# A change to a kernel

A Trainium2 kernel in raw Bass. Each change is traced through the code before it is run; then its result is given, and at the end why.

## The inputs

From the reference program:

~~~python
kernel_name = 'mk_xattn_ffn_d2_seqx_r8_8f30dc'
~~~

The reference program's inputs, by name, type and shape:

~~~text
x: float32 [8, 128, 512]
ctx_4096: float32 [8, 128, 512]
mask_Bx1x4096_ff1: float32 [8, 1, 512]
mask_1x1xSxS2_ff0: float32 [1, 1, 128, 128]
L0_xattn_Wq: float32 [64, 128]
L0_xattn_bq: float32 [64]
L0_xattn_Wk: float32 [64, 128]
L0_xattn_bk: float32 [64]
L0_xattn_Wv: float32 [64, 128]
L0_xattn_bv: float32 [64]
L0_xattn_Wo: float32 [128, 64]
L0_xattn_bo: float32 [128]
L0_ffn_w_gate: float32 [1376, 512]
L0_ffn_w_up: float32 [1376, 512]
L0_ffn_w_down: float32 [512, 1376]
L1_xattn_Wq: float32 [4096, 512]
L1_xattn_Wk: float32 [1024, 512]
L1_xattn_Wv: float32 [1024, 512]
L1_xattn_Wo: float32 [512, 4096]
L1_xattn_q_norm_w: float32 [128]
L1_xattn_k_norm_w: float32 [128]
L1_ffn_w12: float32 [1024, 512]
L1_ffn_b12: float32 [1024]
L1_ffn_w3: float32 [512, 512]
L1_ffn_b3: float32 [512]
~~~

## The kernel

This version passes the check below. Parts that the changes do not touch are left out, as marked.

~~~python
from contextlib import ExitStack
import concourse.bass as bass
from concourse import mybir
F32 = mybir.dt.float32
FR = mybir.dt.float32r
ACT = mybir.ActivationFunctionType
ALU = mybir.AluOpType
AX_X = mybir.AxisListType.X
P = 128
NB = 8
D = 512
KC = D // P
TOK = NB * P
HALF = TOK // 2
EPS = 1e-5
# ... lines 16 to 20 left out
KVH, GROUP, HD = 8, 4, 128
INTER = 1376
CH0 = (INTER + P - 1) // P
CH1 = D // P
def wait(eng, sem, value):
    if isinstance(value, int) and value <= 0:
        return
    eng.wait_ge(sem, value)
def build(nc, A, out):
    with ExitStack() as ctx:
# ... lines 31 to 34 left out
        ps = ctx.enter_context(nc.psum_tensor("ps", [P, 8, 512], F32))
# ... lines 36 to 38 left out
        ident = g_("ident", [P, P])
        ones_col = g_("ones_col", [P, 1])
        neghalf = g_("neghalf", [P, NB * 4])
        stats = g_("stats", [P, NB, 6])
        meanvar = g_("meanvar", [P, NB, 2])
        vareps = g_("vareps", [P, NB])
        rstd = g_("rstd", [P, NB])
        kT_dram = nc.dram_tensor("kT_scratch", (KVH, HD, TOK), F32, kind="Internal").ap()
        v_dram = nc.dram_tensor("v_scratch", (KVH, P, NB, HD), F32, kind="Internal").ap()
        with ExitStack() as l0:
# ... lines 49 to 93 left out
            gel_hi = a_("gel_hi", [E0, 2, 512], FR)
            gel_lo = a_("gel_lo", [E0, 2, 512], FR)
            delta0 = work0[:, 0].rearrange("p a s n -> p a (s n)")[:, 0:2]
        rest = ctx.enter_context(ExitStack())
# ... lines 98 to 114 stand in the diff
        pT_hi = r_("pT_hi", [P, 2, GROUP * P], FR)
        pT_lo = r_("pT_lo", [P, 2, GROUP * P], FR)
        mask1 = r_("mask1", [P, P])
        qvar = r_("qvar", [P, 4, GROUP])
        rq = r_("rq", [P, 2, 4, GROUP])
        negmax = r_("negmax", [P, NB, GROUP])
        psum1 = r_("psum1", [P, NB, GROUP])
        rden1 = r_("rden1", [P, NB, GROUP])
        b12 = r_("b12", [P, 2, CH1])
# ... lines 124 to 131 stand in the diff
        with ExitStack() as ff:
            t_ = alloc(ff)
            ffn_hi = t_("ffn_hi", [P, 2, 3 * D], FR)
            ffn_lo = t_("ffn_lo", [P, 2, 3 * D], FR)
            silu = t_("silu", [P, 2, 512])
            gated = t_("gated", [P, 2, 512])
            gT_hi = t_("gT_hi", [P, 2, 512], FR)
            gT_lo = t_("gT_lo", [P, 2, 512], FR)
        names = """const_in x_in kvw_in0 kvw_in1 ctxT_in ctx_in mask_in maskb_ready maskb_in0 maskb_in1 kT_written v_written
            const_ready ident_zero ident_ready col_ready wst_hi_ready wst_lo_ready kvw_hi_ready kvw_lo_ready
            factor_ready stat_step l0_rstd_ready xn_ready xh_ready xl_ready th_ready tl_ready vaug_ready
            k_done k_copied ksum_ready krstd_step knorm_ready stack_done neghi_ready stack_ready v0_done
            v0_ready v_done v_copied kT_done kT_copied
# ... lines 145 to 154 stand in the diff
        FF = [{n: sem(f"ffn{i}_{n}") for n in (
# ... lines 156 to 161 stand in the diff
        def _(sp):
            for dst, src in ((wst_stage[:], A["wst"]), (stack_col[:, 0:6], A["stack_col"]), (wv0[:], A["wv0"]),
# ... lines 164 to 167 left out
            sp.dma_start(x[:], A["x"].rearrange("b p s -> p b s")).then_inc(S["x_in"], 16)
# ... lines 169 to 200 left out
            def ffn_load(i, c, slot):
                sp.wait_ge(FF[i]["wlo_ready"], c - 1)
                sp.dma_start(ffn_stage[:, slot], A[f"ffn{i}"][bass.ds(c, 1)].rearrange("a p n -> p (a n)"))\
                  .then_inc(FF[i][f"w_in{slot}"], 16)
            ffn_load(0, 2, 0)
            sp.wait_ge(S["x0_ready"], NB)
            sp.dma_start(mask1[:], A["mask1"]).then_inc(S["att_const_in"], 16)
            sp.dma_start(b12[:], A["b12"]).then_inc(S["att_const_in"], 16)
            sp.dma_start(b3[:], A["b3"].partition_broadcast(P)).then_inc(S["att_const_in"], 16)
            sp.wait_ge(S["kT_written"], 16 * NB)
            sp.wait_ge(S["v_written"], 16 * NB)
            def att_load(g):
# ... lines 213 to 220 stand in the diff
                sp.dma_start(wo_stage[:], A["wo"][bass.ds(g, 1)].rearrange("a p h n -> p (a h) n"))\
                  .then_inc(S["wo_in"], 16)
            att_load(0)
            with sp.Fori(3, CH0 - 1, 2) as c:
# ... lines 225 to 228 left out
            sp.wait_ge(FF[0]["wlo_ready"], CH0)
            for c in range(2):
                sp.dma_start(ffn_stage[:, c], A["ffn1"][c]).then_inc(FF[1][f"w_in{c}"], 16)
# ... lines 232 to 238 stand in the diff
        def _(pool):
            V = nc.gpsimd
            V.memset(ident[:], 0.0).then_inc(S["ident_zero"], 1)
            V.memset(neghalf[:], -0.5).then_inc(S["const_ready"], 1)
# ... lines 243 to 248 left out
            V.tensor_tensor(wst_lo[:], wst_stage[:], wst_hi[:].bitcast(F32), ALU.subtract).then_inc(S["wst_lo_ready"], 1)
            pool.wait_ge(S["const_ready"], 2)
            pool.wait_ge(S["stat_step"], 17)
            V.tensor_tensor(rstd[:], vareps[:], neghalf[:, 0:NB], ALU.pow).then_inc(S["l0_rstd_ready"], 1)
# ... lines 253 to 260 left out
            V.tensor_tensor(wkv_lo[:, 0], kv_stage, wkv_hi[:, 0].bitcast(F32), ALU.subtract).then_inc(S["kvw_lo_ready"], 1)
            pool.wait_ge(S["kvw_hi_ready"], 2)
            V.tensor_tensor(wkv_lo[:, 1], kv_stage, wkv_hi[:, 1].bitcast(F32), ALU.subtract).then_inc(S["kvw_lo_ready"], 1)
            def l0_step(b, last=False):
                pool.wait_ge(S["krstd_step"], 2 * b + 1)
                V.tensor_tensor(krstd[:], kvar[:], neghalf[:, 0:KVH], ALU.pow).then_inc(S["krstd_step"], 1)
                pool.wait_ge(S["krstd_step"], 2 * b + 2)
                wait(pool, S["kT_done"], 2 * b)
# ... lines 269 to 271 left out
                    lows(b + 1)
            l0_step(0)
# ... lines 274 to 282 stand in the diff
                 .then_inc(FF[i]["wlo_ready"], 1)
            def ffn(i, n):
                for c in range(2):
                    ffn_low(i, c, c)
                if n > 4:
                    with pool.Fori(2, n - 1, 2) as c:
                        ffn_low(i, c, 0)
                        ffn_low(i, c + 1, 1)
                    ffn_low(i, n - 1, 0)
# ... lines 292 to 298 stand in the diff
                V.tensor_tensor(lo[:], stage[:], hi[:].bitcast(F32), ALU.subtract).then_inc(S[f"{name}_lo_ready"], 1)
            def q_rstd(g, half):
                pool.wait_ge(S["qvar_ready"], 2 * g + half + 1)
                V.tensor_tensor(rq[:, half], qvar[:], neghalf[:].rearrange("p (a b) -> p a b", b=GROUP)[:, 0:4],
                                ALU.pow).then_inc(S["rq_ready"], 1)
            def normalise(g, b):
                pool.wait_ge(S["rden_ready"], NB * g + b + 1)
                V.tensor_tensor(prob[:, b % 4], prob[:, b % 4],
# ... lines 307 to 313 stand in the diff
                    normalise(g, b)
                low("wo", wo_lo, wo_stage, wo_hi, g)
                q_rstd(g, 1)
                if not last:
                    low("wq", wq_lo, wq_stage, wq_hi, g + 1)
# ... lines 319 to 329 stand in the diff
            def copy(o, i):
                return nc.scalar.activation(o, i, ACT.Copy)
            act.wait_ge(S["const_in"], 16 * 8)
            copy(wst_hi[:], wst_stage[:]).then_inc(S["wst_hi_ready"], 1)
            copy(mask_sel[:], mask_sel_s[:]).then_inc(S["wst_hi_ready"], 1)
            copy(wo0_hi[:], wo0_stage[:]).then_inc(S["wo0_split"], 1)
            act.wait_ge(S["ctxT_in"], 16)
            copy(ctxT_hi[:], ctxT_stage[:]).then_inc(S["th_ready"], 1)
            act.wait_ge(S["xn_ready"], 1)
            copy(xn0_hi[:], xn0[:]).then_inc(S["xh_ready"], 1)
            act.wait_ge(S["kvw_in0"], 16)
            copy(wkv_hi[:, 0], kv_stage).then_inc(S["kvw_hi_ready"], 1)
# ... lines 342 to 396 left out
            for b in range(NB):
# ... lines 398 to 400 left out
                nc.scalar.activation(gel[:, b % 2], ps[0:E0, b % 2], ACT.Gelu).then_inc(S["gelu_ready"], 1)
                act.wait_ge(S["gelu_ready"], b + 1)
                if b >= 2:
                    act.wait_ge(S["wo0_done"], b - 1)
                copy(gel_hi[:, b % 2], gel[:, b % 2]).then_inc(S["gelhi_ready"], 1)
# ... lines 406 to 412 stand in the diff
                wait(act, FF[i]["down_done"], NB * (c - 1))
                copy(ffn_hi[:, slot], ffn_stage[:, slot]).then_inc(FF[i]["whi_ready"], 1)
            def ffn_act(i, c, slot, prefetch):
                for half in range(2):
                    act.wait_ge(FF[i]["gu_done"], 2 * c + half + 1)
                    wait(act, FF[i]["gated_ready"], 2 * c + half - 1)
                    bias = b12[:, 0, c:c + 1] if i == 1 else 0.0
                    nc.scalar.activation(silu[:, half], ps[:, half], ACT.Silu, bias=bias)\
                      .then_inc(FF[i]["silu_ready"], 1)
                    act.wait_ge(FF[i]["gated_ready"], 2 * c + half + 1)
                    wait(act, FF[i]["down_done"], NB * (c - 1) + 4 + 4 * half)
                    copy(gT_hi[:, half], gated[:, half]).then_inc(FF[i]["ghi_ready"], 1)
                    if half == 0 and prefetch:
                        ffn_high(i, c + 1, 1 - slot)
            def ffn(i, n):
                ffn_high(i, 0, 0)
                ffn_act(i, 0, 0, True)
                if n > 4:
                    with act.Fori(1, n - 2, 2) as c:
                        ffn_act(i, c, 1, True)
                        ffn_act(i, c + 1, 0, True)
                    ffn_act(i, n - 2, 1, True)
                    ffn_act(i, n - 1, 0, False)
                else:
                    for c in range(1, n):
                        ffn_act(i, c, c % 2, c < n - 1)
            act.wait_ge(S["kT_written"], 16 * NB)
            act.wait_ge(S["v_written"], 16 * NB)
            ln(0)
            ffn(0, CH0)
            def high(name, hi, stage, g):
                act.wait_ge(S[f"{name}_in"], 16 * (g + 1))
                copy(hi[:], stage[:]).then_inc(S[f"{name}_hi_ready"], 1)
            def q_out(g, half, h):
                n = 8 * g + 4 * half + h
# ... lines 448 to 456 stand in the diff
                    e = nc.scalar.activation(prob[:, b % 4, h], prob[:, b % 4, h], ACT.Exp,
                                             bias=negmax[:, b, h:h + 1], accum_out=psum1[:, b, h:h + 1])
                e.then_inc(S["exp_ready"], 1)
            def p_part(g, b):
# ... lines 461 to 501 stand in the diff
            att_step(0, first=True)
# ... lines 503 to 508 stand in the diff
                    o_high(KVH - 1, 3 + j)
            o_high(KVH - 1, 7)
            ln(2)
            ffn(1, CH1)
        @block.vector
        def _(dve):
            V = nc.vector
# ... lines 516 to 518 left out
            V.tensor_tensor(stack_col[:, 6:10].rearrange("p (a b) -> p a b", b=2),
# ... lines 520 to 536 stand in the diff
                                meanvar[:, bass.ds(b, 1), 0:1].rearrange("p a s -> p (a s)"),
                                rstd[:, bass.ds(b, 1)], ALU.subtract, ALU.mult).then_inc(S["xn_ready"], 1)
# ... lines 539 to 542 left out
                wait(dve, S["stack_done"], 4 * b)
                V.tensor_scalar(mask_bias[:], mask_step[:], MASKED, None, ALU.add).then_inc(S["maskb_ready"], 1)
# ... lines 545 to 548 left out
            V.tensor_tensor(wo0_lo[:], wo0_stage[:], wo0_hi[:].bitcast(F32), ALU.subtract).then_inc(S["wo0_split"], 1)
# ... lines 550 to 608 left out
            def add0(b):
                dve.wait_ge(S["wo0_done"], b + 1)
                dve.wait_ge(S[f"maskb_in{b % 2}"], 16 * (b // 2 + 1))
                V.scalar_tensor_tensor(delta0[:, b % 2], ps[:, 2 + b % 2], bo0[:], mask_b[:, b % 2],
                                       ALU.add, ALU.mult).then_inc(S["delta0_ready"], 1)
                dve.wait_ge(S["delta0_ready"], b + 1)
                V.tensor_tensor(x[:, b], x[:, b], delta0[:, b % 2], ALU.add).then_inc(S["x0_ready"], 1)
            gel_low(0)
            for b in range(NB):
# ... lines 618 to 637 stand in the diff
                dve.wait_ge(FF[i]["silu_ready"], 2 * c + half + 1)
                bias = b12[:, 1, c:c + 1] if i == 1 else 0.0
                wait(dve, FF[i]["glo_ready"], 2 * c + half - 1)
                V.scalar_tensor_tensor(gated[:, half], ps[:, 2 + half], bias, silu[:, half], ALU.add, ALU.mult)\
                 .then_inc(FF[i]["gated_ready"], 1)
# ... lines 643 to 674 stand in the diff
                V.tensor_scalar(qvar[:], ps[:, 7, 0:16].rearrange("p (b h) -> p b h", b=4), 1.0 / HD, EPS,
                                ALU.mult, ALU.add).then_inc(S["qvar_ready"], 1)
            def soft(g, b):
                n = 8 * g + b
                dve.wait_ge(S["s_done"], n + 1)
                dve.wait_ge(S["rq_ready"], 2 * g + b // 4 + 1)
                wait(dve, S["t_done"], n - 3)
# ... lines 682 to 688 left out
            def denominators(g, b):
                n = 8 * g + b
                dve.wait_ge(S["exp_ready"], n + 1)
                V.reciprocal(rden1[:, b], psum1[:, b]).then_inc(S["rden_ready"], 1)
# ... lines 693 to 699 stand in the diff
                dve.wait_ge(S["ohi_ready"], n + 1)
                V.tensor_tensor(oT_lo[:, b % 4], ps[:, 5].rearrange("p (h n) -> p h n", h=GROUP),
                                oT_hi[:, b % 4].bitcast(F32), ALU.subtract).then_inc(S["olo_ready"], 1)
            def x_add(g, t):
                n = 8 * g + t
                dve.wait_ge(S["wo_done"], n + 1)
# ... lines 706 to 757 stand in the diff
            def three(o, w_hi, w_lo, m_hi, m_lo, start, stop):
                T.matmul(o, w_hi, m_hi, start=start, stop=False)
                T.matmul(o, w_hi, m_lo, start=False, stop=False)
                return T.matmul(o, w_lo, m_hi, start=False, stop=stop)
            def project(o, w, bank, done):
# ... lines 763 to 765 left out
                last.then_inc(S[done], 1)
            def scores(pair, q):
                wait(pe, S["sub0_ready"], pair)
# ... lines 769 to 776 left out
            def spread(pair, q, bank):
# ... lines 778 to 784 left out
                def times_v(r):
                    pe.wait_ge(S[("t0_by_act", "t0_by_dve")[r % 2]], 2 * pair + r // 2 + 1)
                    for s in range(4):
                        head, patch = 4 * (s // 2) + r, s % 2
                        last = T.matmul(pv[:, patch, head], pT0[:, r, s], v_aug[:, 2 * q + patch, head],
                                        start=True, stop=True)
                    return last
# ... lines 792 to 863 left out
            for b in range(NB):
                if b + 1 < NB:
                    turn_o(b + 1)
                pe.wait_ge(S["gello_ready"], b + 1)
# ... lines 868 to 881 stand in the diff
                    for k in range(KC):
                        cols = slice(u * D + k * P, u * D + (k + 1) * P)
# ... lines 884 to 890 stand in the diff
                    wait(pe, FF[i]["x_added"], NB * c + t - 3)
                    toks = slice((t % 4) * P, (t % 4 + 1) * P)
# ... lines 893 to 916 stand in the diff
                if h == 0:
                    wait(pe, S["qvar_ready"], 2 * g + half)
                for b in range(4):
                    last = T.matmul(ps[:, 7, 4 * b + h:4 * b + h + 1], q_sq[:, h, b * P:(b + 1) * P], ones_col[:],
                                    start=True, stop=True)
                last.then_inc(S["ss_done"], 1)
# ... lines 923 to 943 stand in the diff
                if b == 0:
                    pe.wait_ge(S["v_lo_ready"], g + 1)
                pe.wait_ge(S["ptlo_ready"], n + 1)
                wait(pe, S["olo_ready"], n)
                three(ps[:, 5], v_hi[:, b], v_lo[:, b], pT_hi[:, b % 2], pT_lo[:, b % 2], True, True)\
                    .then_inc(S["pv_done"], 1)
            def output(g, t, after_output=False):
                n = 8 * g + t
                if t == 0:
# ... lines 953 to 959 stand in the diff
                    last = three(ps[:, t % 2], oT_hi[:, t % 4, h], oT_lo[:, t % 4, h], wo_hi[:, h], wo_lo[:, h],
                                 h == 0, h == GROUP - 1)
                last.then_inc(S["wo_done"], 1)
# ... lines 963 to 981 stand in the diff
                    if j >= 1:
                        square_sums(g, 1, j - 1)
# ... lines 984 to 1024 stand in the diff
    import concourse.bacc as _bacc
# ... lines 1026 to 1049 left out
    def ffn(gate, up, down):
        n = -(-gate.shape[0] // P)
        o = np.zeros((n, P, 3 * D), np.float32)
        for u, w in enumerate((gate, up)):
            full = np.zeros((n * P, D), np.float32)
            full[:w.shape[0]] = w
            o[:, :, u * D:(u + 1) * D] = full.reshape(n, P, KC, P).transpose(0, 3, 2, 1).reshape(n, P, D)
        full = np.zeros((n * P, D), np.float32)
        full[:down.shape[1]] = down.T
        o[:, :, 2 * D:] = full.reshape(n, P, D)
        return o
# ... lines 1061 to 1095 left out
~~~

## The check

Each version is built for the chip and then run in the instruction-level simulator with its race detector on. The run must end, and the outputs must be finite and agree with the reference within bounds. A version can fail by a data race, a semaphore race, a deadlock, NaN or inf, wrong values, a read of memory that it has not written, or a refusal by the build. The simulator fills memory that was never written with NaN and refuses most reads of bytes that still belong to an earlier tile.

## Change 1, to the kernel above

~~~diff
--- before.py
+++ after.py
@@ -98,17 +98,15 @@
         r_ = alloc(rest)
         hT_hi = r_("hT_hi", [P, KC, TOK], FR)
         hT_lo = r_("hT_lo", [P, KC, TOK], FR)
-        xn = r_("xn", [P, 2, D])
+        xn = r_("xn", [P, 4, D])
         wq_stage = r_("wq_stage", [P, GROUP, KC, P])
         wo_stage = r_("wo_stage", [P, GROUP, D])
-        kT_stage = r_("kT_stage", [P, TOK])
+        kT = r_("kT", [P, TOK])
         v_stage = r_("v_stage", [P, NB, HD])
         wq_hi = r_("wq_hi", [P, GROUP, KC, P], FR)
         wq_lo = r_("wq_lo", [P, GROUP, KC, P], FR)
         wo_hi = r_("wo_hi", [P, GROUP, D], FR)
         wo_lo = r_("wo_lo", [P, GROUP, D], FR)
-        kT_hi = r_("kT_hi", [P, TOK], FR)
-        kT_lo = r_("kT_lo", [P, TOK], FR)
         v_hi = r_("v_hi", [P, NB, HD], FR)
         v_lo = r_("v_lo", [P, NB, HD], FR)
         prob = r_("prob", [P, 4, GROUP, P])
@@ -124,8 +122,7 @@
         b3 = r_("b3", [P, D])
         with ExitStack() as att:
             t_ = alloc(att)
-            qT_hi = t_("qT_hi", [P, GROUP, HALF], FR)
-            qT_lo = t_("qT_lo", [P, GROUP, HALF], FR)
+            qT = t_("qT", [P, GROUP, HALF])
             q_sq = t_("q_sq", [P, GROUP, HALF])
             oT_hi = t_("oT_hi", [P, 4, GROUP, P], FR)
             oT_lo = t_("oT_lo", [P, 4, GROUP, P], FR)
@@ -145,10 +142,10 @@
             s0_done max0_ready sub0_ready exp0_ready t0_done t0_by_act t0_by_dve pv0_done rden0_ready o0_ready
             oT0_done gelu_ready gelhi_ready gello_ready wo0_done delta0_ready x0_ready wo0_split
             wq_in wo_in kT_in v_in att_const_in out_written
-            wq_hi_ready wq_lo_ready wo_hi_ready wo_lo_ready kT_hi_ready kT_lo_ready v_hi_ready v_lo_ready
-            q_done sq_ready qhi_ready qlo_ready ss_done qvar_ready rq_step rq_ready
+            wq_hi_ready wq_lo_ready wo_hi_ready wo_lo_ready v_hi_ready v_lo_ready
+            q_done sq_ready q_copied ss_done qvar_ready rq_step rq_ready
             s_done masked_ready negmax_ready exp_ready rden_ready pn_ready
-            t_done pthi_ready ptlo_ready pv_done ohi_ready olo_ready wo_done x_added""".split()
+            t_done pthi_ready ptlo_ready pv_done ohi_ready olo_ready wo_done x_added result_ready""".split()
         S = {n: sem(n) for n in names}
         LN = [{n: sem(f"ln{i}_{n}") for n in ("step", "rstd_ready", "xn_ready", "t_done", "hi_ready", "lo_ready")}
               for i in range(3)]
@@ -156,6 +153,8 @@
             "w_in0", "w_in1", "whi_ready", "wlo_ready", "gu_done", "silu_ready", "gated_ready", "ghi_ready",
             "glo_ready", "down_done", "x_added")} for i in range(2)]
         A_BANK, B_BANK = 6, 7
+        T_BANKS = 4, 6
+        LN_BANKS = (((1, 3), (1, 3)), ((2, 3), (2, 3)), ((2, 3), (1, 3)))
         scores0 = ps[:, 0:4, :].rearrange("p a (s n) -> p a s n", s=4)
         block = ctx.enter_context(nc.Block())
         @block.sync
@@ -213,8 +212,8 @@
                 wait(sp, S["wq_lo_ready"], g)
                 sp.dma_start(wq_stage[:], A["wq"][bass.ds(g, 1)].rearrange("a p h k n -> p (a h) k n"))\
                   .then_inc(S["wq_in"], 16)
-                wait(sp, S["kT_lo_ready"], g)
-                sp.dma_start(kT_stage[:], kT_dram[bass.ds(g, 1)].rearrange("a p n -> p (a n)")).then_inc(S["kT_in"], 16)
+                wait(sp, S["s_done"], 8 * g)
+                sp.dma_start(kT[:], kT_dram[bass.ds(g, 1)].rearrange("a p n -> p (a n)")).then_inc(S["kT_in"], 16)
                 wait(sp, S["v_lo_ready"], g)
                 sp.dma_start(v_stage[:], v_dram[bass.ds(g, 1)].rearrange("a p b d -> p (a b) d")).then_inc(S["v_in"], 16)
                 wait(sp, S["wo_lo_ready"], g)
@@ -232,7 +231,7 @@
             for c in range(2, CH1):
                 ffn_load(1, c, c % 2)
             for t in range(NB):
-                sp.wait_ge(FF[1]["x_added"], NB * (CH1 - 1) + t + 1)
+                sp.wait_ge(S["result_ready"], t + 1)
                 sp.dma_start(out[t], x[:, t]).then_inc(S["out_written"], 16)
             sp.wait_ge(S["out_written"], 16 * NB)
         @block.gpsimd
@@ -274,9 +273,11 @@
             with pool.Fori(1, NB - 1) as b:
                 l0_step(b)
             l0_step(NB - 1, last=True)
-            def ln_rstd(i):
-                pool.wait_ge(LN[i]["step"], 17)
-                V.tensor_tensor(rstd[:], vareps[:], neghalf[:, 0:NB], ALU.pow).then_inc(LN[i]["rstd_ready"], 1)
+            def ln_rstd(i, half):
+                pool.wait_ge(LN[i]["step"], 9 * half + 9)
+                tiles = slice(4 * half, 4 * half + 4)
+                V.tensor_tensor(rstd[:, tiles], vareps[:, tiles], neghalf[:, tiles], ALU.pow)\
+                 .then_inc(LN[i]["rstd_ready"], 1)
             def ffn_low(i, c, slot):
                 pool.wait_ge(FF[i]["whi_ready"], c + 1)
                 V.tensor_tensor(ffn_lo[:, slot], ffn_stage[:, slot], ffn_hi[:, slot].bitcast(F32), ALU.subtract)\
@@ -292,7 +293,8 @@
                 else:
                     for c in range(2, n):
                         ffn_low(i, c, c % 2)
-            ln_rstd(0)
+            ln_rstd(0, 0)
+            ln_rstd(0, 1)
             ffn(0, CH0)
             def low(name, lo, stage, hi, g):
                 pool.wait_ge(S[f"{name}_hi_ready"], g + 1)
@@ -307,7 +309,6 @@
                                 rden1[:, b].unsqueeze(2).broadcast_to([P, GROUP, P]), ALU.mult)\
                  .then_inc(S["pn_ready"], 1)
             def att_step(g, last=False):
-                low("kT", kT_lo, kT_stage, kT_hi, g)
                 q_rstd(g, 0)
                 low("v", v_lo, v_stage, v_hi, g)
                 for b in range(4):
@@ -319,11 +320,13 @@
                 for b in range(4, 8):
                     normalise(g, b)
             low("wq", wq_lo, wq_stage, wq_hi, 0)
-            ln_rstd(1)
+            ln_rstd(1, 0)
+            ln_rstd(1, 1)
             with pool.Fori(0, KVH - 1) as g:
                 att_step(g)
             att_step(KVH - 1, last=True)
-            ln_rstd(2)
+            ln_rstd(2, 0)
+            ln_rstd(2, 1)
             ffn(1, CH1)
         @block.scalar
         def _(act):
@@ -406,7 +409,8 @@
             def ln(i):
                 for t in range(NB):
                     act.wait_ge(LN[i]["t_done"], t + 1)
-                    copy(hT_hi[:, :, t * P:(t + 1) * P], ps[:, t % 2].rearrange("p (k n) -> p k n", k=KC))\
+                    copy(hT_hi[:, :, t * P:(t + 1) * P],
+                         ps[:, LN_BANKS[i][t // 4][t % 2]].rearrange("p (k n) -> p k n", k=KC))\
                         .then_inc(LN[i]["hi_ready"], 1)
             def ffn_high(i, c, slot):
                 act.wait_ge(FF[i][f"w_in{slot}"], 8 * c + (8 if slot else 16))
@@ -448,9 +452,6 @@
                 act.wait_ge(S["q_done"], n + 1)
                 wait(act, S["ss_done"], n - 3)
                 nc.scalar.activation(q_sq[:, h], ps[:, h % 2], ACT.Square).then_inc(S["sq_ready"], 1)
-                if h == 0:
-                    wait(act, S["s_done"], 8 * g + 4 * half)
-                copy(qT_hi[:, h], ps[:, h % 2]).then_inc(S["qhi_ready"], 1)
             def exps(g, b):
                 act.wait_ge(S["negmax_ready"], 8 * g + b + 1)
                 for h in range(GROUP):
@@ -461,41 +462,41 @@
                 n = 8 * g + b
                 act.wait_ge(S["t_done"], n + 1)
                 wait(act, S["pv_done"], n - 1)
-                copy(pT_hi[:, b % 2], ps[:, 4]).then_inc(S["pthi_ready"], 1)
+                copy(pT_hi[:, b % 2], ps[:, T_BANKS[b % 2]]).then_inc(S["pthi_ready"], 1)
             def o_high(g, b):
                 n = 8 * g + b
                 act.wait_ge(S["pv_done"], n + 1)
                 wait(act, S["wo_done"], n - 3)
                 copy(oT_hi[:, b % 4], ps[:, 5].rearrange("p (h n) -> p h n", h=GROUP)).then_inc(S["ohi_ready"], 1)
             def att_step(g, first=False, last=False):
-                if first:
-                    high("kT", kT_hi, kT_stage, g)
                 for j in range(4):
                     q_out(g, 0, j)
                     if not first:
+                        if j == 0:
+                            exps(g - 1, 7)
                         p_part(g - 1, 4 + j)
-                        if j == 0:
-                            high("kT", kT_hi, kT_stage, g)
-                        else:
+                        if j >= 1:
                             o_high(g - 1, 3 + j)
                 if not first:
                     o_high(g - 1, 7)
                 high("v", v_hi, v_stage, g)
-                for j in range(4):
+                for j in range(3):
                     exps(g, j)
                 if not first:
                     act.wait_ge(S["wo_done"], 8 * g)
                 high("wo", wo_hi, wo_stage, g)
                 for j in range(4):
                     q_out(g, 1, j)
+                    if j == 0:
+                        exps(g, 3)
                     p_part(g, j)
                     if j >= 1:
                         o_high(g, j - 1)
-                o_high(g, 3)
                 if not last:
                     act.wait_ge(S["q_done"], 8 * g + 8)
                     high("wq", wq_hi, wq_stage, g + 1)
-                for j in range(4, 8):
+                o_high(g, 3)
+                for j in range(4, 7):
                     exps(g, j)
             high("wq", wq_hi, wq_stage, 0)
             ln(1)
@@ -503,6 +504,7 @@
             with act.Fori(1, KVH - 1) as g:
                 att_step(g)
             att_step(KVH - 1, last=True)
+            exps(KVH - 1, 7)
             for j in range(4):
                 p_part(KVH - 1, 4 + j)
                 if j >= 1:
@@ -520,17 +522,19 @@
                             stack_col[:, 0:4].rearrange("p (a b) -> p a b", b=2),
                             stack_col[:, 4:6].unsqueeze(1).broadcast_to([P, 2, 2]), ALU.mult)\
              .then_inc(S["col_ready"], 1)
-            def layer_stats(s, before):
-                for t in range(NB):
-                    before(t)
-                    V.bn_stats(stats[:, t], x[:, t]).then_inc(s, 1)
-                for t in range(NB):
-                    dve.wait_ge(s, t + 1)
-                    a = V.bn_aggr(meanvar[:, t], stats[:, t])
-                    a.then_inc(s, 1)
-                dve.wait_ge(s, 2 * NB)
-                V.tensor_scalar(vareps[:], meanvar[:, :, 1], EPS, None, ALU.add).then_inc(s, 1)
-            layer_stats(S["stat_step"], lambda t: dve.wait_ge(S["x_in"], 16) if t == 0 else None)
+            def tile_stats(s, t):
+                V.bn_stats(stats[:, t], x[:, t]).then_inc(s, 1)
+            def variances(s, tiles, done):
+                for n, t in enumerate(tiles):
+                    dve.wait_ge(s, done + n + 1)
+                    V.bn_aggr(meanvar[:, t], stats[:, t]).then_inc(s, 1)
+                dve.wait_ge(s, done + 2 * len(tiles))
+                V.tensor_scalar(vareps[:, tiles[0]:tiles[-1] + 1], meanvar[:, tiles[0]:tiles[-1] + 1, 1], EPS, None,
+                                ALU.add).then_inc(s, 1)
+            dve.wait_ge(S["x_in"], 16)
+            for t in range(NB):
+                tile_stats(S["stat_step"], t)
+            variances(S["stat_step"], range(NB), 0)
             def normal0(b):
                 wait(dve, S["xl_ready"], b)
                 V.tensor_scalar(xn0[:], x[:, bass.ds(b, 1)].rearrange("p a s -> p (a s)"),
@@ -618,20 +622,23 @@
                 if b + 1 < NB:
                     gel_low(b + 1)
                 add0(b)
-            def ln(i, before):
-                layer_stats(LN[i]["step"], before)
-                dve.wait_ge(LN[i]["rstd_ready"], 1)
-                def xn_tile(t):
-                    if t >= 2:
-                        dve.wait_ge(LN[i]["t_done"], t - 1)
-                    V.tensor_scalar(xn[:, t % 2], x[:, t], meanvar[:, t, 0:1], rstd[:, t:t + 1],
+            def ln_stat(i, t, sem_x, added):
+                dve.wait_ge(sem_x, added)
+                tile_stats(LN[i]["step"], t)
+            def ln_var(i, half):
+                variances(LN[i]["step"], range(4 * half, 4 * half + 4), 9 * half)
+            def ln_normal(i, half):
+                dve.wait_ge(LN[i]["rstd_ready"], half + 1)
+                for t in range(4 * half, 4 * half + 4):
+                    if half:
+                        dve.wait_ge(LN[i]["t_done"], t - 3)
+                    V.tensor_scalar(xn[:, t % 4], x[:, t], meanvar[:, t, 0:1], rstd[:, t:t + 1],
                                     ALU.subtract, ALU.mult).then_inc(LN[i]["xn_ready"], 1)
-                xn_tile(0)
-                for t in range(NB):
-                    if t + 1 < NB:
-                        xn_tile(t + 1)
+            def ln_low(i, half):
+                for t in range(4 * half, 4 * half + 4):
                     dve.wait_ge(LN[i]["hi_ready"], t + 1)
-                    V.tensor_tensor(hT_lo[:, :, t * P:(t + 1) * P], ps[:, t % 2].rearrange("p (k n) -> p k n", k=KC),
+                    V.tensor_tensor(hT_lo[:, :, t * P:(t + 1) * P],
+                                    ps[:, LN_BANKS[i][half][t % 2]].rearrange("p (k n) -> p k n", k=KC),
                                     hT_hi[:, :, t * P:(t + 1) * P].bitcast(F32), ALU.subtract)\
                      .then_inc(LN[i]["lo_ready"], 1)
             def ffn_gate(i, c, half):
@@ -643,32 +650,57 @@
                 dve.wait_ge(FF[i]["ghi_ready"], 2 * c + half + 1)
                 V.tensor_tensor(gT_lo[:, half], gated[:, half], gT_hi[:, half].bitcast(F32), ALU.subtract)\
                  .then_inc(FF[i]["glo_ready"], 1)
-            def ffn_add(i, c, half):
+            def ffn_add(i, c, half, after=lambda t: None):
                 for t in range(4 * half, 4 * half + 4):
                     dve.wait_ge(FF[i]["down_done"], NB * c + t + 1)
                     V.tensor_tensor(x[:, t], x[:, t], ps[:, 4 + t % 4], ALU.add).then_inc(FF[i]["x_added"], 1)
-            def ffn_step(i, c, first=False):
-                ffn_gate(i, c, 0)
-                if not first:
+                for t in range(4 * half, 4 * half + 4):
+                    after(t)
+            def ffn(i, n, ln_next=None):
+                ln_normal(2 * i, 1)
+                ln_low(2 * i, 1)
+                ffn_gate(i, 0, 0)
+                ffn_gate(i, 0, 1)
+                ffn_add(i, 0, 0)
+                def step(c):
+                    ffn_gate(i, c, 0)
                     ffn_add(i, c - 1, 1)
-                ffn_gate(i, c, 1)
-                ffn_add(i, c, 0)
-            def ffn(i, n):
-                ffn_step(i, 0, first=True)
+                    ffn_gate(i, c, 1)
+                    ffn_add(i, c, 0)
                 if n > 4:
-                    with dve.Fori(1, n) as c:
-                        ffn_step(i, c)
+                    with dve.Fori(1, n - 1) as c:
+                        step(c)
                 else:
-                    for c in range(1, n):
-                        ffn_step(i, c)
-                ffn_add(i, n - 1, 1)
-            ln(0, lambda t: dve.wait_ge(S["x0_ready"], t + 1))
-            ffn(0, CH0)
-            def q_low(g, half, h):
+                    for c in range(1, n - 1):
+                        step(c)
+                def stat(t):
+                    if ln_next is not None:
+                        ln_stat(ln_next, t, FF[i]["x_added"], NB * (n - 1) + t + 1)
+                ffn_gate(i, n - 1, 0)
+                ffn_add(i, n - 2, 1)
+                ffn_add(i, n - 1, 0, stat)
+                if ln_next is not None:
+                    ln_var(ln_next, 0)
+                ffn_gate(i, n - 1, 1)
+                if ln_next is not None:
+                    ln_normal(ln_next, 0)
+                ffn_add(i, n - 1, 1, stat)
+                if ln_next is not None:
+                    ln_var(ln_next, 1)
+                    ln_low(ln_next, 0)
+            for half in range(2):
+                for t in range(4 * half, 4 * half + 4):
+                    ln_stat(0, t, S["x0_ready"], t + 1)
+                ln_var(0, half)
+            ln_normal(0, 0)
+            ln_low(0, 0)
+            ffn(0, CH0, ln_next=1)
+            def q_copy(g, half, h):
                 n = 8 * g + 4 * half + h
-                dve.wait_ge(S["qhi_ready"], n + 1)
-                V.tensor_tensor(qT_lo[:, h], ps[:, h % 2], qT_hi[:, h].bitcast(F32), ALU.subtract)\
-                 .then_inc(S["qlo_ready"], 1)
+                dve.wait_ge(S["sq_ready"], n + 1)
+                if h == 0:
+                    wait(dve, S["s_done"], 8 * g + 4 * half)
+                V.tensor_copy(qT[:, h], ps[:, h % 2]).then_inc(S["q_copied"], 1)
             def q_var(g, half):
                 dve.wait_ge(S["ss_done"], 8 * g + 4 * half + 4)
                 wait(dve, S["rq_ready"], 2 * g + half)
@@ -693,7 +725,7 @@
             def p_part(g, b):
                 n = 8 * g + b
                 dve.wait_ge(S["pthi_ready"], n + 1)
-                V.tensor_tensor(pT_lo[:, b % 2], ps[:, 4], pT_hi[:, b % 2].bitcast(F32), ALU.subtract)\
+                V.tensor_tensor(pT_lo[:, b % 2], ps[:, T_BANKS[b % 2]], pT_hi[:, b % 2].bitcast(F32), ALU.subtract)\
                  .then_inc(S["ptlo_ready"], 1)
             def o_low(g, b):
                 n = 8 * g + b
@@ -706,52 +738,71 @@
                 V.tensor_tensor(x[:, t], x[:, t], ps[:, t % 2], ALU.add).then_inc(S["x_added"], 1)
             def att_step(g, first=False):
                 for j in range(4):
-                    q_low(g, 0, j)
+                    if first:
+                        ln_one(4 + j)
+                    q_copy(g, 0, j)
                     if not first:
+                        if j == 0:
+                            denominators(g - 1, 7)
                         p_part(g - 1, 4 + j)
                         if j >= 1:
                             o_low(g - 1, 3 + j)
-                if not first:
-                    o_low(g - 1, 7)
                 for j in range(4):
                     if not first:
                         x_add(g - 1, 4 + j)
+                        if j == 0:
+                            o_low(g - 1, 7)
                     if j == 0:
                         q_var(g, 0)
                     soft(g, j)
                     if j >= 1:
                         denominators(g, j - 1)
-                denominators(g, 3)
                 for j in range(4):
-                    q_low(g, 1, j)
+                    q_copy(g, 1, j)
+                    if j == 0:
+                        denominators(g, 3)
                     p_part(g, j)
                     if j >= 1:
                         o_low(g, j - 1)
-                o_low(g, 3)
                 for j in range(4):
                     x_add(g, j)
                     if j == 0:
+                        o_low(g, 3)
                         q_var(g, 1)
                     soft(g, 4 + j)
                     if j >= 1:
                         denominators(g, 4 + j - 1)
-                denominators(g, 7)
-            ln(1, lambda t: dve.wait_ge(FF[0]["x_added"], NB * (CH0 - 1) + t + 1))
+            def ln_one(t):
+                dve.wait_ge(LN[1]["hi_ready"], t + 1)
+                V.tensor_tensor(hT_lo[:, :, t * P:(t + 1) * P],
+                                ps[:, LN_BANKS[1][1][t % 2]].rearrange("p (k n) -> p k n", k=KC),
+                                hT_hi[:, :, t * P:(t + 1) * P].bitcast(F32), ALU.subtract)\
+                 .then_inc(LN[1]["lo_ready"], 1)
+            ln_normal(1, 1)
             dve.wait_ge(S["att_const_in"], 48)
             att_step(0, first=True)
             with dve.Fori(1, KVH) as g:
                 att_step(g)
+            denominators(KVH - 1, 7)
             for j in range(4):
                 p_part(KVH - 1, 4 + j)
                 if j >= 1:
                     o_low(KVH - 1, 3 + j)
+                ln_stat(2, j, S["x_added"], NB * (KVH - 1) + j + 1)
+            ln_var(2, 0)
             o_low(KVH - 1, 7)
+            x_add(KVH - 1, 4)
+            ln_normal(2, 0)
+            for j in range(1, 4):
+                x_add(KVH - 1, 4 + j)
             for j in range(4):
-                x_add(KVH - 1, 4 + j)
-            ln(2, lambda t: dve.wait_ge(S["x_added"], NB * (KVH - 1) + t + 1))
-            V.tensor_tensor(x[:], x[:], b3[:].unsqueeze(1).broadcast_to([P, NB, D]), ALU.add).then_inc(S["stat_step"], 1)
-            dve.wait_ge(S["stat_step"], 18)
+                ln_stat(2, 4 + j, S["x_added"], NB * (KVH - 1) + 5 + j)
+            ln_var(2, 1)
+            ln_low(2, 0)
             ffn(1, CH1)
+            for t in range(NB):
+                dve.wait_ge(FF[1]["x_added"], NB * (CH1 - 1) + t + 1)
+                V.tensor_tensor(x[:, t], x[:, t], b3[:], ALU.add).then_inc(S["result_ready"], 1)
         @block.tensor
         def _(pe):
             T = nc.tensor
@@ -868,14 +919,14 @@
                 wait(pe, S["delta0_ready"], b - 1)
                 three(ps[:, 2 + b % 2], wo0_hi[:], wo0_lo[:], gel_hi[:, b % 2], gel_lo[:, b % 2], True, True)\
                     .then_inc(S["wo0_done"], 1)
-            def ln(i):
-                for t in range(NB):
-                    pe.wait_ge(LN[i]["xn_ready"], t + 1)
-                    wait(pe, LN[i]["lo_ready"], t - 1)
-                    for k in range(KC):
-                        last = T.transpose(ps[:, t % 2, k * P:(k + 1) * P], xn[:, t % 2, k * P:(k + 1) * P], ident[:])
-                    last.then_inc(LN[i]["t_done"], 1)
-            def gate_up(i, c, slot, half):
+            def ln_turn(i, t):
+                pe.wait_ge(LN[i]["xn_ready"], t + 1)
+                wait(pe, LN[i]["lo_ready"], t - 1)
+                bank = LN_BANKS[i][t // 4][t % 2]
+                for k in range(KC):
+                    last = T.transpose(ps[:, bank, k * P:(k + 1) * P], xn[:, t % 4, k * P:(k + 1) * P], ident[:])
+                last.then_inc(LN[i]["t_done"], 1)
+            def gate_up(i, c, slot, half, between=lambda u: None):
                 pe.wait_ge(FF[i]["wlo_ready"], c + 1)
                 wait(pe, FF[i]["gated_ready"], 2 * c + half - 1)
                 for u, bank in ((0, half), (1, 2 + half)):
@@ -884,7 +935,9 @@
                         toks = slice(half * HALF, (half + 1) * HALF)
                         last = three(ps[:, bank], ffn_hi[:, slot, cols], ffn_lo[:, slot, cols],
                                      hT_hi[:, k, toks], hT_lo[:, k, toks], k == 0, k == KC - 1)
-                last.then_inc(FF[i]["gu_done"], 1)
+                    if u == 1:
+                        last.then_inc(FF[i]["gu_done"], 1)
+                    between(u)
             def down(i, c, slot, half):
                 pe.wait_ge(FF[i]["glo_ready"], 2 * c + half + 1)
                 for t in range(4 * half, 4 * half + 4):
@@ -893,24 +946,36 @@
                     three(ps[:, 4 + t % 4], gT_hi[:, half, toks], gT_lo[:, half, toks],
                           ffn_hi[:, slot, 2 * D:], ffn_lo[:, slot, 2 * D:], True, True)\
                         .then_inc(FF[i]["down_done"], 1)
-            def ffn_step(i, c, slot, first=False):
-                gate_up(i, c, slot, 0)
-                if not first:
+            def ffn(i, n):
+                for t in range(4):
+                    ln_turn(2 * i, t)
+                pe.wait_ge(LN[2 * i]["lo_ready"], 4)
+                def turn_two(u):
+                    ln_turn(2 * i, 4 + 2 * u)
+                    ln_turn(2 * i, 5 + 2 * u)
+                gate_up(i, 0, 0, 0, turn_two)
+                pe.wait_ge(LN[2 * i]["lo_ready"], NB)
+                gate_up(i, 0, 0, 1)
+                down(i, 0, 0, 0)
+                def step(c, slot):
+                    gate_up(i, c, slot, 0)
                     down(i, c - 1, 1 - slot, 1)
-                gate_up(i, c, slot, 1)
-                down(i, c, slot, 0)
-            def ffn(i, n):
-                pe.wait_ge(LN[i * 2]["lo_ready"], NB)
-                ffn_step(i, 0, 0, first=True)
+                    gate_up(i, c, slot, 1)
+                    down(i, c, slot, 0)
                 if n > 4:
-                    with pe.Fori(1, n, 2) as c:
-                        ffn_step(i, c, 1)
-                        ffn_step(i, c + 1, 0)
+                    with pe.Fori(1, n - 2, 2) as c:
+                        step(c, 1)
+                        step(c + 1, 0)
+                    step(n - 2, 1)
                 else:
-                    for c in range(1, n):
-                        ffn_step(i, c, c % 2)
-                down(i, n - 1, (n - 1) % 2, 1)
-            ln(0)
+                    for c in range(1, n - 1):
+                        step(c, c % 2)
+                slot = (n - 1) % 2
+                gate_up(i, n - 1, slot, 0)
+                down(i, n - 2, 1 - slot, 1)
+                down(i, n - 1, slot, 0)
+                gate_up(i, n - 1, slot, 1)
+                down(i, n - 1, slot, 1)
             ffn(0, CH0)
             def square_sums(g, half, h):
                 pe.wait_ge(S["sq_ready"], 8 * g + 4 * half + h + 1)
@@ -923,21 +988,20 @@
             def score(g, b):
                 n = 8 * g + b
                 if b == 0:
-                    pe.wait_ge(S["kT_lo_ready"], g + 1)
+                    pe.wait_ge(S["kT_in"], 16 * (g + 1))
                 if b % 4 == 0:
-                    pe.wait_ge(S["qlo_ready"], n + 4)
+                    pe.wait_ge(S["q_copied"], n + 4)
                 wait(pe, S["masked_ready"], n - 1)
                 for h in range(GROUP):
                     q, k = slice((b % 4) * P, (b % 4 + 1) * P), slice(b * P, (b + 1) * P)
-                    last = three(ps[:, 2 + b % 2, h * P:(h + 1) * P], qT_hi[:, h, q], qT_lo[:, h, q],
-                                 kT_hi[:, k], kT_lo[:, k], True, True)
+                    last = T.matmul(ps[:, 2 + b % 2, h * P:(h + 1) * P], qT[:, h, q], kT[:, k], start=True, stop=True)
                 last.then_inc(S["s_done"], 1)
             def turn_p(g, b):
                 n = 8 * g + b
                 pe.wait_ge(S["pn_ready"], n + 1)
-                wait(pe, S["ptlo_ready"], n)
+                wait(pe, S["ptlo_ready"], n - 1)
                 for h in range(GROUP):
-                    last = T.transpose(ps[:, 4, h * P:(h + 1) * P], prob[:, b % 4, h], ident[:])
+                    last = T.transpose(ps[:, T_BANKS[b % 2], h * P:(h + 1) * P], prob[:, b % 4, h], ident[:])
                 last.then_inc(S["t_done"], 1)
             def times_v(g, b):
                 n = 8 * g + b
@@ -953,7 +1017,7 @@
                     pe.wait_ge(S["wo_lo_ready"], g + 1)
                 pe.wait_ge(S["olo_ready"], n + 1)
                 if t % 4 < 2 and not after_output:
-                    pe.wait_ge(S["qlo_ready"], 8 * g + (7 if t < 4 else 11) + t % 4)
+                    pe.wait_ge(S["q_copied"], 8 * g + (7 if t < 4 else 11) + t % 4)
                 else:
                     pe.wait_ge(S["x_added"], n - 1)
                 for h in range(GROUP):
@@ -963,19 +1027,23 @@
             def att_step(g, first=False):
                 for j in range(4):
                     queries_after(g, 0, j, first)
+                    if first:
+                        ln_turn(1, 4 + j)
                     if j >= 1:
                         square_sums(g, 0, j - 1)
                     if not first:
                         turn_p(g - 1, 4 + j)
                         if j >= 1:
                             times_v(g - 1, 3 + j)
-                if not first:
-                    times_v(g - 1, 7)
                 for j in range(4):
                     if not first:
                         output(g - 1, 4 + j)
+                        if j == 0:
+                            times_v(g - 1, 7)
                     if j == 0:
                         square_sums(g, 0, 3)
+                        if first:
+                            pe.wait_ge(LN[1]["lo_ready"], NB)
                     score(g, j)
                 for j in range(4):
                     queries_after(g, 1, j, first)
@@ -984,41 +1052,40 @@
                     turn_p(g, j)
                     if j >= 1:
                         times_v(g, j - 1)
-                times_v(g, 3)
                 for j in range(4):
                     output(g, j)
                     if j == 0:
+                        times_v(g, 3)
                         square_sums(g, 1, 3)
                     score(g, 4 + j)
             def queries_after(g, half, h, first):
                 n = 8 * g + 4 * half + h
                 pe.wait_ge(S["wq_lo_ready"], g + 1)
                 if h >= 2:
-                    pe.wait_ge(S["qlo_ready"], n - 1)
+                    pe.wait_ge(S["q_copied"], n - 1)
                 elif half == 0 and not first:
                     pe.wait_ge(S["x_added"], 8 * g - 5 + h)
                 elif half == 1 and not first:
                     pe.wait_ge(S["x_added"], 8 * g - 1 + h)
                 elif half == 1:
-                    pe.wait_ge(S["qlo_ready"], 3 + h)
+                    pe.wait_ge(S["q_copied"], 3 + h)
                 for k in range(KC):
                     toks = slice(half * HALF, (half + 1) * HALF)
                     last = three(ps[:, h % 2], wq_hi[:, h, k], wq_lo[:, h, k], hT_hi[:, k, toks], hT_lo[:, k, toks],
                                  k == 0, k == KC - 1)
                 last.then_inc(S["q_done"], 1)
-            ln(1)
-            pe.wait_ge(LN[1]["lo_ready"], NB)
+            for t in range(4):
+                ln_turn(1, t)
+            pe.wait_ge(LN[1]["lo_ready"], 4)
             att_step(0, first=True)
             with pe.Fori(1, KVH) as g:
                 att_step(g)
+            turn_p(KVH - 1, 4)
             for j in range(4):
-                turn_p(KVH - 1, 4 + j)
-                if j >= 1:
-                    times_v(KVH - 1, 3 + j)
-            times_v(KVH - 1, 7)
-            for j in range(4):
+                if j < 3:
+                    turn_p(KVH - 1, 5 + j)
+                times_v(KVH - 1, 4 + j)
                 output(KVH - 1, 4 + j, after_output=True)
-            ln(2)
             ffn(1, CH1)
 def kernel(**inputs):
     import numpy as np
~~~

### Trace

1. The diff in order.
- `xn` grows to four slots. `kT_stage`, `kT_hi`, `kT_lo` become one `kT`, and `qT_hi`/`qT_lo` become one `qT`.
- Semaphores `kT_hi_ready`, `kT_lo_ready`, `qhi_ready`, `qlo_ready` go; `q_copied` and `result_ready` come. `T_BANKS = 4, 6` and `LN_BANKS` are new.
- Sync: the `kT` load waits on `s_done`; each output tile waits on `result_ready`.
- Pool: `ln_rstd` is split by half; the kT low part goes.
- Scalar: `ln` reads `LN_BANKS`; `q_out` loses its copy; `exps(g, 3)` and `exps(g, 7)` move later; `o_high(g, 3)` follows the wq copy.
- Vector: statistics, normalisation and low parts go by half; `ffn` takes `ln_next`; `q_copy` replaces `q_low`; `b3` is added per tile.
- Tensor: `ln_turn` replaces `ln`; `gate_up` takes `between`; `ffn` issues its own turns; `score` is one fp32 matmul; `times_v` and `output` are reordered.

2. Space and aliasing. `kT_hi` and `kT_lo` free 8 KiB per partition, and `xn` takes 4 KiB more, so that group shrinks. The `att` group is now `qT` 0-8 KiB, `q_sq` 8-16, `oT_hi` 16-24, `oT_lo` 24-32. If `alloc` reuses a closed stack's space, `ff` lies over it: `ffn_hi` 0-12, `ffn_lo` 12-24, `silu` 24-28, `gated` 28-32. Does the first `q_sq` write cut into weights still being read? It follows `q_done` 1, from a matmul after every `down` of layer 0's FFN, and the Trainium skill's TensorE page states that MATMULs start and complete in program order. The reads are over by then.

3. Statistics counts, half 0. Four `tile_stats` give `step` 4, four `bn_aggr` give 8, and `vareps` gives 9. Pool waits `9 * half + 9` = 9. Half 1 starts with `done` = 9: its first wait is 10, after `vareps` the count is 18, and Pool waits 18. `rstd_ready` goes to 1 and then 2, as `half + 1` asks. The counts agree.

4. `LN_BANKS[0]` gives banks 1 and 3 for both halves. Could a transpose into bank 1 meet an old GELU read? Vector runs all eight `ln_stat(0, t, S["x0_ready"], t + 1)` before `ln_normal(0, 0)`, so every `wo0_done` and every `gelu_ready` lies behind `xn_ready` 1. The bank is free. Slot reuse in `xn`: tile 4 waits `t_done` 1, tile 7 waits 4. That matches four slots.

5. First FFN entry, PE side. `ln_turn(0, 0)` to `ln_turn(0, 3)` need `xn_ready` 1 to 4 and `lo_ready` at most 2. Then `pe.wait_ge(LN[2 * i]["lo_ready"], 4)` needs Vector's `ln_low(0, 0)`, which needs `hi_ready` 1 to 4. Scalar's `ln(0)` supplies those for t = 0 to 3. PE arrives at `gate_up(i, 0, 0, 0, turn_two)` with `t_done` = 4.

6. Does `gate_up` reach its callback? Its first line is `pe.wait_ge(FF[i]["wlo_ready"], c + 1)`, hence `wlo_ready` at least 1. `between(u)` comes only after the first bank's matmuls. So the transposes of tiles 4 and 5, which carry `t_done` to 5 and 6, stand behind `wlo_ready` 1 on the PE queue.

7. Who raises `wlo_ready`? Only Pool's `ffn_low(i, c, slot)`, whose first line is `pool.wait_ge(FF[i]["whi_ready"], c + 1)`, hence `whi_ready` 1. Pool reaches it after `ln_rstd(0, 0)` and `ln_rstd(0, 1)`, both met by Vector in step 3.

8. Who raises `whi_ready`? Scalar's `ffn_high`, through `.then_inc(FF[i]["whi_ready"], 1)`. Its first call is the first line of Scalar's `ffn(i, n)`. The printed issue order is `ln(0)` followed by `ffn(0, CH0)`, and the diff leaves both lines alone.

9. Scalar's `ln(0)` still runs `for t in range(NB)` with `act.wait_ge(LN[i]["t_done"], t + 1)`. At t = 4 it waits for `t_done` 5. Scalar is one queue, and the skill calls it strict FIFO, so `ffn_high(0, 0, 0)` cannot pass that wait.

10. Closing the circle with values. Scalar waits `t_done` >= 5 (value 4). PE, which alone raises it, waits `wlo_ready` >= 1 (value 0). Pool waits `whi_ready` >= 1 (value 0). Scalar would raise that only after its own wait. Could another printed line raise one of the three? `t_done` of `LN` comes only from `ln_turn`, and `ln_turn(0, 4)` occurs only in `turn_two`. Before the change PE ran all of `ln(0)` before `ffn(0, CH0)`, so Scalar's eight waits were met first. The cycle depends on no timing.

11. Vector meanwhile. `ln_normal(0, 1)` issues tiles 4 to 7, its waits `t_done` 1 to 4 being met, and then `ln_low(0, 1)` waits `hi_ready` 5, which Scalar never gives. It joins the stall without breaking the circle. The same order stands at `ln(2)` followed by `ffn(1, CH1)`.

12. Attention, briefly. `turn_p` waits `ptlo_ready` n - 1, right for two banks: at n = 2 it needs the reader of n = 0, in bank 4, to be finished. `times_v(g, 3)` waits `olo_ready` 8g + 3, given by `o_low(g, 2)`, which Vector issues before `x_add(g, 0)`. For `kT`, the DMA for g waits `s_done` 8g, so every score matmul of g - 1 is done, and `score(g, 0)` waits `kT_in` 16(g + 1). `qT` is rewritten only after `s_done` 8g + 4·half. For g = 1 to 6, `exps(g, 7)` is issued in the next step after `q_out(g + 1, 0, 0)`, whose query waits only `x_added` 8g + 3. No second circle shows here.

13. Weighing. The cycle of steps 6 to 10 comes at the first layer norm before the first FFN, before the attention of step 12, on every schedule. No race was found ahead of it. The run should stall with PE, Scalar, Pool and Vector waiting, and the forecast is a deadlock.

Verdict before the run: it deadlocks (chance of passing: 3 in 100).

### Result

The version deadlocked.

~~~text
DeadlockException: Deadlock detected!
simulate(): machine quiescent with 54 timeline(s) still parked — deadlock:
  core 0 I-139: parked on SemWait { wait: SyncWait { sync_type: semaphore, id: 216, ant_name: Some("ffn0_wlo_ready"), wait_mode: sem_ge_imm, wait_value: Some(1), wait_reg: None }, receive_overhead_ns: 0 }
  core 0 I-1665: parked on SemWait { wait: SyncWait { sync_type: semaphore, id: 199, ant_name: Some("ln0_hi_ready"), wait_mode: sem_ge_imm, wait_value: Some(5), wait_reg: None }, receive_overhead_ns: 7 }
  core 0 I-287: parked on SemWait { wait: SyncWait { sync_type: semaphore, id: 215, ant_name: Some("ffn0_whi_ready"), wait_mode: sem_ge_imm, wait_value: Some(1), wait_reg: None }, receive_overhead_ns: 35 }
[cut]
~~~

## Trying a fix

Step 10's circle: the cut message shows `ffn0_wlo_ready` 1, `ffn0_whi_ready` 1 and step 11's `ln0_hi_ready` 5. `ln(2)` matches. `ln(1)` hides another: Scalar needs `t_done` 7, behind PE's `square_sums(0, 0, 0)`, awaiting `sq_ready` 1 from Scalar's later `q_out`. Scalar must interleave.

~~~diff
--- before.py
+++ after.py
@@ -407,6 +407,8 @@
                     act.wait_ge(S["wo0_done"], b - 1)
                 copy(gel_hi[:, b % 2], gel[:, b % 2]).then_inc(S["gelhi_ready"], 1)
-            def ln(i):
-                for t in range(NB):
+            def ln(i, tiles=range(NB)):
+                for t in tiles:
+                    if i != 1 and t == 4:
+                        ffn_high(i // 2, 0, 0)
                     act.wait_ge(LN[i]["t_done"], t + 1)
                     copy(hT_hi[:, :, t * P:(t + 1) * P],
@@ -430,5 +432,4 @@
                         ffn_high(i, c + 1, 1 - slot)
             def ffn(i, n):
-                ffn_high(i, 0, 0)
                 ffn_act(i, 0, 0, True)
                 if n > 4:
@@ -471,4 +472,6 @@
             def att_step(g, first=False, last=False):
                 for j in range(4):
+                    if first:
+                        ln(1, range(4 + j, 5 + j))
                     q_out(g, 0, j)
                     if not first:
@@ -500,5 +503,5 @@
                     exps(g, j)
             high("wq", wq_hi, wq_stage, 0)
-            ln(1)
+            ln(1, range(4))
             att_step(0, first=True)
             with act.Fori(1, KVH - 1) as g:
~~~

`ffn_high` now precedes the wait for `t_done` 5, so `whi_ready` and `wlo_ready` reach 1. At `ln(2)` it still follows `t_done` 4, after every attention matmul, so writing `ffn_hi` over `qT` should be ordered. Scalar then takes tile 4 + j before `q_out(0, 0, j)`, matching PE and Vector. All counts stay. The remaining risk is a race in the reordered attention or a left-out line; passing is likelier than not. Chance of passing: 80 in 100.

The patched version deadlocked.

~~~text
DeadlockException: Deadlock detected!
simulate(): machine quiescent with 46 timeline(s) still parked — deadlock:
  core 0 I-1219: parked on SemWait { wait: SyncWait { sync_type: semaphore, id: 189, ant_name: Some("pv_done"), wait_mode: sem_ge_imm, wait_value: Some(64), wait_reg: None }, receive_overhead_ns: 4 }
  core 0 I-202: parked on SemWait { wait: SyncWait { sync_type: semaphore, id: 227, ant_name: Some("ffn1_wlo_ready"), wait_mode: sem_ge_imm, wait_value: Some(1), wait_reg: None }, receive_overhead_ns: 0 }
  core 0 I-2224: parked on SemWait { wait: SyncWait { sync_type: semaphore, id: 190, ant_name: Some("ohi_ready"), wait_mode: sem_ge_imm, wait_value: Some(64), wait_reg: None }, receive_overhead_ns: 7 }
  core 0 I-2226: parked on DeviceAcquire { device: Engine { engine: DVE, component: WAIT_STAGE }, role: OTHER, parts: DeviceParts { mask: 65535, mode: 0 } }
[cut]
~~~

### A second try, on top of the first

The first fault is gone; one that it hid now shows. In the cut message Scalar waits `pv_done` 64 in `o_high(KVH - 1, 7)` and Vector `ohi_ready` 64 in `o_low(KVH - 1, 7)`; `ffn1_wlo_ready` 1 is likely sync's `ffn_load(1, 2, 0)`. Change 1 merged PE's last loops, so `output(KVH - 1, 6, after_output=True)` precedes `times_v(KVH - 1, 7)`, the source of `pv_done` 64. That output has n = 62 and waits `x_added` 61, which `x_add(KVH - 1, 4)` gives. Vector has it behind `o_low(KVH - 1, 7)`: a circle. The repair must issue that `x_add` first, as `att_step` does with `x_add(g - 1, 4)` before `o_low(g - 1, 7)`. Swapping on Vector keeps PE's merged loop.

~~~diff
--- before.py
+++ after.py
@@ -794,6 +794,6 @@
                 ln_stat(2, j, S["x_added"], NB * (KVH - 1) + j + 1)
             ln_var(2, 0)
+            x_add(KVH - 1, 4)
             o_low(KVH - 1, 7)
-            x_add(KVH - 1, 4)
             ln_normal(2, 0)
             for j in range(1, 4):
~~~

`x_add(KVH - 1, 4)` needs `wo_done` 61 from `output(KVH - 1, 4)`, which needs `olo_ready` 61, already given. `x_added` 61 then frees `output(KVH - 1, 6)` and `times_v(KVH - 1, 7)`. The last output waits 62 from `x_add(KVH - 1, 5)`, behind only `ln_normal(2, 0)`, which Pool's `rstd_ready` 1 releases. Counts and banks are unchanged. The second FFN has not yet run, so a race there remains the risk; passing is likely. Chance of passing: 86 in 100.

The patched version passed the check.

The run confirms both patches together, in the simulator and not on a chip; none of the mended places was run alone. The patch cures the circles and keeps the change's split. On Vector `o_low(KVH - 1, 7)` now stands behind the wait for `wo_done` 61, which PE's order puts before `pv_done` 64 in any case. In the second forecast "behind only `ln_normal(2, 0)`" is false: `x_add(KVH - 1, 5)` also follows `o_low(KVH - 1, 7)`.

## Why change 1 failed

The deciding rule comes from the code: a queue must not wait for an increment that, through other queues, depends on an instruction it issues later. Scalar broke it at both FFN entries and at attention's entry. Before the change, PE ran every turn of a layer norm before the stage that followed, so Scalar's eight waits were met.

The runs showed a second fault, on Vector, under the same rule. The change placed each last output of PE right after its `times_v`, inside one loop, so an output's wait for `x_added` came to stand before a later `times_v`. Vector still took its last `o_low` ahead of every remaining `x_add`. Before the change all four `times_v` came before the first of these outputs, so that order was harmless.

The skill's strict FIFO for ScalarE and VectorE, with PE's matmuls in program order, means that a chip would hang at these places too.

The trace in hindsight. Steps 6 to 10 decided the first run. Of the waits they derived, the message bears out Pool's `whi_ready` 1; its `wlo_ready` 1 may be sync's, since `ffn_load(0, 2, 0)` waits for the same count. Step 11's `hi_ready` 5 is confirmed, and its repeat at `ln(2)` was removed before it could run.

Step 12 is false where it says "No second circle shows here". At attention's entry Scalar runs all eight of `ln(1)`, while PE stops at `square_sums(0, 0, 0)` after `ln_turn(1, 5)`, so `t_done` stays at 6. No run showed this circle by itself, because the first one came earlier and the first try mended both. Attention's end held another, which the second run showed: step 12 did not follow the last loop of PE against Vector's last `o_low` and `x_add`. In the patched version none of them remains.

Step 12's "waits only `x_added` 8g + 3" is also inexact: `queries_after` first waits for `wq_lo_ready`, at g + 2 for that query.

To carry over. When one engine's loop over tiles is split or merged and part of it moves behind a wait in another stage, check, at each entry and each tail where the stage is used, that no other engine waits for the moved part ahead of an instruction on which the moved part depends.
